# A change to a kernel

A Trainium2 kernel in raw Bass. Each change is traced through the code before it is run; then its result is given, and at the end why.

## The inputs

From the reference program:

~~~python
kernel_name = 'mk_conv_preact_d4_conv_nchw16_r4_758e38'
~~~

The reference program's inputs, by name, type and shape:

~~~text
x: float32 [8, 16, 128, 128]
L0_conv_weights: float32 [16, 16, 3, 3]
L0_conv_biases: float32 [16]
L2_conv_weight: float32 [16, 16, 3, 3]
L3_conv_K: float32 [3, 3, 16, 16]
~~~

## The kernel

This version passes the check below. Parts that the changes do not touch are left out, as marked.

~~~python
import concourse.bass as bass
import numpy as np
from concourse import mybir
from contextlib import ExitStack
B, C, H, W = 8, 16, 128, 128
G = 8
GC = C // G
EPS = 1e-5
TAPS = 3
WIN = 8
OUT_ROWS = WIN - TAPS + 1
NBLK = -(-H // OUT_ROWS)
LAST_ROW = H + 1 - WIN
OP = OUT_ROWS * C
FULL = (NBLK - 1) * OUT_ROWS
SPLIT_G = [(0, 4), (4, 4), (8, 4), (12, 4), (16, 4), (20, 2)]
NG = len(SPLIT_G)
# ... lines 18 to 61 left out
def at(per, b, n=0):
    return b * per + n
def wait(eng, sem, value):
    if isinstance(value, int) and value <= 0:
        return
    eng.wait_ge(sem, value)
# ... lines 68 to 71 left out
def build(nc, x, w0, b0, w2, w3, consts, y, rows_dram):
    x1_dram = nc.dram_tensor("x1_dram", (B, H, C, W), mybir.dt.float32, kind="Internal").ap()
    f32, f32r = mybir.dt.float32, mybir.dt.float32r
    ALU, ACT, AX = mybir.AluOpType, mybir.ActivationFunctionType, mybir.AxisListType
    ctx = ExitStack()
    with ctx:
# ... lines 78 to 81 left out
        def sem(name):
            return ctx.enter_context(nc.semaphore(name))
# ... lines 84 to 103 left out
        class Conv:
            def __init__(self, name, weights, stat, d=None):
# ... lines 106 to 118 left out
                self.s_win = sem(f"win_{name}_loaded")
                self.s_stat = sem(f"stat_{name}_ready")
# ... lines 121 to 123 left out
                self.s_fix = sem(f"win_{name}_fixed")
                self.s_w = sem(f"w_{name}_ready")
                self.s_dh = sem(f"dh_{name}_ready")
                self.s_dl = sem(f"dl_{name}_ready")
                self.s_acc = sem(f"acc_{name}_ready")
                self.s_out = sem(f"out_{name}_ready")
                self.s_chain = sem(f"chain_{name}")
        class Lodger:
            def __init__(self, name, own, win, d, out, w):
                self.name, self.base, self.stat = name, own.base, own.stat
                self.win, self.d, self.out, self.w, self.scaled = win.win, d.d, out.out, w.w, w.scaled
                self.col = sb(f"col_{name}", [128, 16])
                self.mv = sb(f"mv_{name}", [128, 2, 2])
                self.bn = sb(f"bn_{name}", [128, NBLK // 3 + 1, 6])
                self.s_win = own.s_win
                self.s_stat, self.s_sum, self.s_ve, self.s_sd = own.s_stat, own.s_sum, own.s_ve, own.s_sd
                self.s_fix, self.s_w, self.s_dh, self.s_dl = own.s_fix, own.s_w, own.s_dh, own.s_dl
                self.s_acc, self.s_out, self.s_chain = own.s_acc, own.s_out, own.s_chain
# ... lines 142 to 147 stand in the diff
        x2 = sb("x2", [H, C, W])
        DN = sb("DN", [H, C, W])
        DS = sb("DS", [H, C, W])
# ... lines 151 to 155 left out
        tC = sb("tC", [128, 6, G])
        pick = sb("pick", [128, 2, G])
# ... lines 158 to 173 left out
        s_x1st = sem("x1_stored")
        s_x1_pool = sem("x1_rows_0_loaded_by_pool")
        sB_bn, sB_sum, sB_ve, sB_sd = (sem(f"rows_B_{n}") for n in ("stat", "sum", "var", "sqrt"))
        sC_bn, sC_sum, sC_ve, sC_sd = (sem(f"rows_C_{n}") for n in ("stat", "sum", "var", "sqrt"))
# ... lines 178 to 194 left out
        s_x2 = sem("x2_ready")
        s_ycol = sem("y_column_ready")
        s_y = sem("y_stored")
# ... lines 198 to 203 stand in the diff
        ON_SP, ON_ACT, ON_POOL = 0, 1, 2
# ... lines 205 to 213 stand in the diff
        n_y = OUT_ROWS + 1
        n_x1st = NG + 1
        n_xd = WIN + 2
        def is_int(b, n):
            return isinstance(b, int) and b == n
# ... lines 219 to 233 stand in the diff
            elif c is cA2 or c is cA and is_int(b, 3):
                eng.wait_ge(cA.s_acc, NG * (b - 1))
            elif not (c is cA0 or c is cA and is_int(b, 1)):
                wait(eng, c.s_acc, at(NG, b))
# ... lines 238 to 242 left out
        def load_x_rows(sp, b):
            win = A_of(b).win
            sp.wait_ge(cA.s_dl, NG * (b - 1) if is_int(b, 2) or is_int(b, 3) else at(NG, b))
            done = s_x_2 if is_int(b, 2) else cA.s_win
            for r in range(WIN):
                sp.dma_start(win[C * r:C * (r + 1), 1:NBLK - 1, :],
                             by_row(x, b, window_row(1) + r, NBLK - 2)).then_inc(done, 16)
            for k in (0, NBLK - 1):
                h0 = window_row(k)
                lo, hi = max(h0, 0), min(h0 + WIN, H)
                sp.dma_start(win[(lo - h0) * C:(hi - h0) * C, k, :],
                             x[bass.ds(b, 1), :, lo:hi, :].rearrange("b c h w -> (b h) c w")).then_inc(done, 16)
        def load_x(eng, b, queue):
            win = A_of(b).win
            eng.wait_ge(s_zero, b + 1)
            for g in range(NG):
                k0, kn = SPLIT_G[g]
                for k in range(k0, k0 + kn):
                    if k % 3 == queue:
                        h0 = window_row(k)
                        lo, hi = max(h0, 0), min(h0 + WIN, H)
                        eng.dma_start(win[(lo - h0) * C:(hi - h0) * C, k, :],
                                      x[bass.ds(b, 1), :, lo:hi, :].rearrange("b c h w -> (b h) c w"))\
                            .then_inc((s_x01p if queue == ON_POOL else s_x01)[b][g], 16)
        def rows_from_windows(eng, g, queue):
            eng.wait_ge(cA.s_out, g + 1)
            k0, kn = SPLIT_G[g]
            out = cA0.out
            for k in range(k0, k0 + kn):
                if k % 3 == queue and k < NBLK - 1:
                    eng.dma_start(x1[OUT_ROWS * k:OUT_ROWS * (k + 1), :, :], out[:, k, :])\
                        .then_inc(s_x1_pool if queue == ON_POOL else s_x1, 16)
                elif k % 3 == queue:
                    first_row = FULL - (LAST_ROW + 1)
                    eng.dma_start(x1[FULL:H, :, :], out[first_row * C:OP, k, :]).then_inc(s_x1, 16)
        def store_x1(sp, b, g):
            sp.wait_ge(cA.s_out, at(NG, b, g + 1))
            k0, kn = SPLIT_G[g]
# ... lines 281 to 286 left out
            if g == NG - 1:
                first = FULL - (LAST_ROW + 1)
                sp.dma_start(x1_dram[bass.ds(b, 1), FULL:H, :, :].rearrange("b h c w -> (b h c) w"),
                             out[first * C:OP, NBLK - 1, :]).then_inc(s_x1st, 16)
        def load_x1(sp, b):
# ... lines 292 to 294 left out
            sp.wait_ge(s_x1st, at(16 * n_x1st, b))
# ... lines 296 to 306 left out
        def store_x2(sp, b, ch):
            sp.wait_ge(s_x2, at(NCHK, b, ch + 1))
            cs = slice(NMAT * ch, NMAT * (ch + 1))
            sp.dma_start(rows_dram[1:H + 1, cs, :], x2[:, cs, :]).then_inc(s_xs, 16)
        def store_x2_edges(sp, b):
            sp.wait_ge(s_x2, at(NCHK, b, NCHK))
            sp.dma_start(rows_dram[0:1, :, :], x2[H - 1:H, :, :]).then_inc(s_xs, 16)
            sp.dma_start(rows_dram[H + 1:H + 2, :, :], x2[0:1, :, :]).then_inc(s_xs, 16)
        def load_x2(sp, b, g):
            if g == 0:
                wait(sp, cC.s_dl, at(NG, b))
                if is_int(b, 0):
                    sp.wait_ge(cA.s_dl, 3 * NG)
                sp.wait_ge(s_xs, at(16 * n_xs, b, 16 * n_xs))
            k0, kn = SPLIT_G[g]
# ... lines 322 to 325 left out
            sp.dma_start(cC.win[:, k0:k0 + regular, :], windows(OUT_ROWS * k0, regular)).then_inc(cC.s_win, 16)
            if regular < kn:
                sp.dma_start(cC.win[:, NBLK - 1:NBLK, :], windows(LAST_ROW + 1, 1)).then_inc(cC.s_win, 16)
        def windows_from_windows(sp, b):
            sp.wait_ge(cC.s_out, at(NG, b, NG))
            wait(sp, cD.s_dl, at(NG, b))
            o, w, last = cC.out, cD.win, NBLK - 1
            above = window_row(last) - OUT_ROWS * (last - 1)
            below = OUT_ROWS * last - (LAST_ROW + 1)
            sp.dma_start(w[C:C + OP, :, :], o[:, :, :]).then_inc(cD.s_win, 16)
            sp.dma_start(w[0:C, 1:last, :], o[OP - C:OP, 0:last - 1, :]).then_inc(cD.s_win, 16)
            sp.dma_start(w[0:C, last, :], o[above * C:(above + 1) * C, last - 1, :]).then_inc(cD.s_win, 16)
            sp.dma_start(w[(WIN - 1) * C:, 0:last - 1, :], o[0:C, 1:last, :]).then_inc(cD.s_win, 16)
            sp.dma_start(w[(WIN - 1) * C:, last - 1, :], o[below * C:(below + 1) * C, last, :])\
                .then_inc(cD.s_win, 16)
# ... lines 341 to 348 stand in the diff
                a0, a1 = max(k0, 1), min(k1, last)
                sp.dma_start(w[0:C, a0:a1, :], o[OP - C:OP, a0 - 1:a1 - 1, :]).then_inc(s, 16)
                b1 = min(k1, last - 1)
                sp.dma_start(w[(WIN - 1) * C:, k0:b1, :], o[0:C, k0 + 1:b1 + 1, :]).then_inc(s, 16)
            above = window_row(last) - OUT_ROWS * (last - 1)
            below = OUT_ROWS * last - (LAST_ROW + 1)
            sp.dma_start(w[0:C, last, :], o[above * C:(above + 1) * C, last - 1, :]).then_inc(s_tail[-1], 16)
            sp.dma_start(w[(WIN - 1) * C:, last - 1, :], o[below * C:(below + 1) * C, last, :])\
                .then_inc(s_tail[-1], 16)
# ... lines 358 to 364 stand in the diff
            for r in range(OUT_ROWS):
# ... lines 366 to 384 stand in the diff
            if nxt:
                load_x1(sp, i + 1)
            if is_int(i, 1):
                store_x1(sp, 3, 3)
            if has_C:
# ... lines 390 to 398 left out
            if is_int(i, 0):
                for g in range(4):
                    store_x1(sp, 2, g)
            store_x2(sp, i, 0)
            store_x2(sp, i, 1)
# ... lines 404 to 410 stand in the diff
                store_x1(sp, i + 3, 0)
                store_x1(sp, i + 3, 1)
            if has_A and not is_int(i, 0):
# ... lines 414 to 432 left out
        class Chain:
            def __init__(self, eng, s, per, b, done=0):
                self.eng, self.s, self.per, self.b, self.n = eng, s, per, b, done
            def __call__(self, ins):
                self.n += 1
                ins.then_inc(self.s, 1)
                self.eng.wait_ge(self.s, at(self.per, self.b, self.n))
        MEAN, NEG, VE, SD, T1, T2, INV, OUTB, DEV, ADD, SPARE, PART, SUM = 0, 1, 2, 3, 4, 5, 6, 7, 8, 10, 12, 13, 14
        def col(c, j, n=1, rows=128):
            return c.col[0:rows, j:j + n]
# ... lines 443 to 448 left out
        def shares(dve, link, c, b, main, last):
            rows, j = (OP, 2) if is_D(c) else (128, 0)
            link(dve.tensor_tensor(col(c, PART, rows=rows), last, share[0:rows, j + 1:j + 2], ALU.mult))
            dve.scalar_tensor_tensor(col(c, SUM, rows=rows), main, share[0:rows, j:j + 1],
                                     col(c, PART, rows=rows), ALU.mult, ALU.add).then_inc(c.s_stat, 1)
        def win_stats_1(dve, c, b, *parts):
            last = NBLK // 3
            rows, src = (OP, C_of(b).out) if is_D(c) else (128, c.win)
            per = SPLIT_G[0][1]
            for part in parts:
                if c is cA2 and part == 0:
                    dve.wait_ge(s_x_2, 16 * n_xd)
                elif c is cA and not is_int(b, 1) and part == 0:
                    dve.wait_ge(cA.s_win, at(16 * n_xd, b, -2 * 16 * n_xd))
                for j in (range(3), range(3, 6), range(6, last))[part]:
                    if is_D(c):
                        dve.wait_ge(cC.s_out, at(NG, b, (3 * j + 2) // per + 1))
                    elif is_int(b, 0) or is_int(b, 1):
                        for g in range(3 * j // per, (3 * j + 2) // per + 1):
                            dve.wait_ge(s_x01[b][g], 16 * (SPLIT_G[g][1] - on_pool(*SPLIT_G[g])))
                            dve.wait_ge(s_x01p[b][g], 16 * on_pool(*SPLIT_G[g]))
                    dve.bn_stats(c.bn[0:rows, j, :], src[:, 3 * j:3 * j + 3, :])
                if part == 2:
                    link = Chain(dve, c.s_chain, NWIN, b)
                    link(dve.bn_stats(c.bn[0:rows, last, :], src[:, NBLK - 1, :]))
                    dve.memset(col(c, SPARE), 0.0)
                    dve.bn_aggr(c.mv[0:rows, 0, :], c.bn[0:rows, 0:last, :])
                    link(dve.bn_aggr(c.mv[0:rows, 1, :], c.bn[0:rows, last, :]))
                    shares(dve, link, c, b, c.mv[0:rows, 0, 0:1], c.mv[0:rows, 1, 0:1])
                    assert link.n == NWIN_1
        def win_stats_2(dve, c, b):
            link = Chain(dve, c.s_chain, NWIN, b, NWIN_1)
            rows = OP if is_D(c) else 128
# ... lines 482 to 492 left out
            elif is_D(c):
                dve.wait_ge(cD.s_win, at(16 * n_x3, b, 16 * n_x3))
            first = dve.tensor_scalar(c.win[:, 0, :], c.win[:, 0, :], edge_keep[:, 0:1], col(c, ADD),
                                      ALU.mult, ALU.add)
            if is_tail(c, b):
                first.then_inc(s_first, 1)
# ... lines 499 to 502 left out
            if is_tail(c, b):
                dve.wait_ge(s_first, 1)
                dve.memset(col(c, SPARE), 0.0).then_inc(c.s_fix, 1)
            else:
                last_window(dve, c).then_inc(c.s_fix, 1)
            assert link.n == NWIN_1 + NWIN_2
        def last_window(dve, c):
            return dve.tensor_scalar(c.win[:, NBLK - 1, :], c.win[:, NBLK - 1, :], edge_keep[:, 1:2],
                                     col(c, ADD + 1), ALU.mult, ALU.add)
        def win_stats_3(dve, c, b):
            dve.wait_ge(c.s_sum, at(2, b, 2))
            dve.tensor_scalar(col(c, VE), misc_ps[:, c.stat + 1:c.stat + 2], EPS, None, ALU.add)\
                .then_inc(c.s_ve, 1)
        def win_stats_4(dve, c, b):
            link = Chain(dve, c.s_chain, NWIN, b, NWIN_1 + NWIN_2)
            dve.wait_ge(c.s_sd, at(1, b, 1))
            newton(dve, link, col(c, INV), col(c, VE), col(c, SD), col(c, T1), col(c, T2))
# ... lines 520 to 526 stand in the diff
                .then_inc(c.s_w, 1)
        def low_parts(dve, c, b, g):
            k0, kn = SPLIT_G[g]
            dve.wait_ge(c.s_dh, at(NG, b, g + 1))
            dve.scalar_tensor_tensor(c.d[:, 1, k0:k0 + kn, 1:W + 1], c.win[:, k0:k0 + kn, :], col(c, MEAN),
                                     c.d[:, 0, k0:k0 + kn, 1:W + 1].bitcast(f32),
                                     ALU.subtract, ALU.subtract).then_inc(c.s_dl, 1)
        def low_parts_pool(pool, c, b, g):
            k0, kn = SPLIT_G[g]
            pool.wait_ge(c.s_dh, at(NG, b, g + 1))
            pool.tensor_tensor(c.d[:, 1, k0:k0 + kn, 1:W + 1], c.win[:, k0:k0 + kn, :],
                               c.d[:, 0, k0:k0 + kn, 1:W + 1].bitcast(f32), ALU.subtract).then_inc(c.s_dl, 1)
        def high_parts(act, c, b, g):
            k0, kn = SPLIT_G[g]
            if is_D(c):
                if isinstance(b, int) and b + 4 >= B:
                    act.wait_ge(cA.s_acc, NG * B)
                else:
                    act.wait_ge(cA.s_acc, at(NG, b + 4, g + 1))
            if is_tail(c, b) and g == 2:
                act.wait_ge(s_tail[1], 16 * n_tail[1])
            if is_tail(c, b) and g == 4:
                act.wait_ge(s_tail[2], 16 * n_tail[2])
            if is_tail(c, b) and g == 5:
# ... lines 551 to 561 stand in the diff
                ins = act.activation(c.win[:, k0:k0 + kn, :], c.win[:, k0:k0 + kn, :], ACT.Identity,
                                     bias=col(c, NEG))
            ins.then_inc(c.s_dh, 1)
        def win_mean(pe, c, b):
            rows = OP if is_D(c) else 128
            pe.wait_ge(c.s_stat, at(2, b, 1))
            pe.matmul(misc_ps[:, c.stat:c.stat + 1], same_group[0:rows, :], col(c, SUM, rows=rows),
                      start=True, stop=True).then_inc(c.s_sum, 1)
        def win_var(pe, c, b):
            rows = OP if is_D(c) else 128
            pe.wait_ge(c.s_stat, at(2, b, 2))
            pe.matmul(misc_ps[:, c.stat + 1:c.stat + 2], same_group[0:rows, :], col(c, SUM, rows=rows),
                      start=True, stop=True).then_inc(c.s_sum, 1)
# ... lines 575 to 580 left out
        def row_stats_2(dve, link, st, dev, s_bn, s_sum, at_col, t, b):
# ... lines 582 to 592 left out
            dve.tensor_tensor(sq, sq, halves[:, :, 2], ALU.add).then_inc(s_bn, 1)
        def row_stats_3(dve, link, s_sum, s_ve, at_col, t, b):
# ... lines 595 to 598 left out
            dve.tensor_scalar(t[:, 2, :], t[:, 4, :], EPS, None, ALU.add).then_inc(s_ve, 1)
# ... lines 600 to 615 left out
        def row_mean_C(pe, b):
            row_mean(pe, stC, sC_bn, sC_sum, M_ROWC, b)
        def row_var_C(pe, b):
            row_var(pe, devC, sC_bn, sC_sum, M_ROWC, b)
        def conv_before(c, b):
# ... lines 621 to 627 stand in the diff
            if g == 0:
                pe.wait_ge(c.s_w, at(1, b, 1))
            pe.wait_ge(c.s_dl, at(NG, b, g + 1))
            if is_C(c):
                pe.wait_ge(s_pad, at(NG, b, g + 1))
            if g >= 2:
                pe.wait_ge(c.s_out, at(NG, b, g - 1))
            elif conv_before(c, b) is not None:
                other, image = conv_before(c, b)
                pe.wait_ge(other.s_out, at(NG, image, NG - 1 + g))
            n = 0
            for dx in range(TAPS):
                for wp, dp in ((0, 0), (0, 1), (1, 0)):
                    ins = pe.matmul(conv_ps[g % 2][0:OP, 0:kn, :], c.w[:, wp, dx * OP:(dx + 1) * OP],
                                    c.d[:, dp, k0:k0 + kn, dx:dx + W], start=n == 0, stop=n == 8)
                    n += 1
            ins.then_inc(c.s_acc, 1)
        def conv_out(act, c, b, g):
            k0, kn = SPLIT_G[g]
            act.wait_ge(c.s_acc, at(NG, b, g + 1))
            if g == 0:
                if c is cA2:
                    act.wait_ge(s_x1, x1_moved(1))
                    act.wait_ge(s_x1_pool, 16 * n_x1_pool)
                elif c is cA and not is_int(b, 1):
# ... lines 653 to 659 stand in the diff
                if c is cD:
                    wait(act, s_y, at(16 * n_y, b))
            wn = W - 1 if is_D(c) else W
            act.activation(c.out[:, k0:k0 + kn, 0:wn], conv_ps[g % 2][0:OP, 0:kn, 0:wn], ACT.Identity,
                           bias=col(c, OUTB, rows=OP)).then_inc(c.s_out, 1)
        def copy_column(pool, out, in_):
            p, *n = out.shape
            ones = ones_all[0:p, 0:int(np.prod(n))]
            if len(n) == 3:
                ones = ones.rearrange("p (a k o) -> p a k o", a=n[0], o=1)
            else:
                ones = ones.unsqueeze(2)
# ... lines 672 to 679 stand in the diff
            return SEGS * r + j + 1
        per_z = SEGS * ROUNDS
        per_zh = (STEPS - 1) * ROUNDS
        KEEP_Q = (3, 4, 5, 6, 7, 8)
        def groups_at(part, *slots, first=0):
            return {q: (part, first + n) for n, q in enumerate(slots)}
        D_SLOTS, C_SLOTS, A_SLOTS = (1, 2, 3, 5, 6, 7), (9, 10, 11, 13, 14, 15), (17, 18, 19, 21, 22, 23)
        FILL = {
            "start": {**groups_at("A2", 4, 6, 8, 10, 12, 14), **groups_at("A", 17, 19, 21, 23)},
# ... lines 689 to 697 stand in the diff
        def filler(i, q):
            part, g = FILL[kind_of(i)].get(q, (None, None))
            if part is None:
                return None
            b = {"D": i - 2, "C": i - 1, "A": i + 3, "A2": 2, "A3": 3}[part]
            return {"D": cD, "C": cC, "A": cA, "A2": cA2, "A3": cA}[part], b, g
        def pe_slot(pe, b, q):
            s, r, j = place(q)
            ch = 2 * r + s
            if j == 0:
                pe.wait_ge(s_DS, at(NCHK, b, ch + 1))
                wait(pe, s_x2, at(NCHK, b, ch - 1 if r else s - 1))
# ... lines 710 to 732 left out
        def pe_norm_T(pe, b, ch, out=None):
            pe.wait_ge(s_DN, at(NCHK, b, ch + 1))
            if out is None:
                out = spare_ps
                wait(pe, s_Ta, at(NCHK, b, ch))
# ... lines 738 to 752 left out
        def pe_cycle(pe, i, has_D, has_C, has_A, nxt, load):
            for q in range(SLOTS):
# ... lines 755 to 771 left out
                if has_A and q == 14:
                    win_var(pe, cA, i + 3)
                if nxt and q == 16:
                    pe_norm_T(pe, i + 1, 3)
                if nxt and q == 19:
# ... lines 777 to 802 stand in the diff
        def win_sqrt(act, c, b):
            act_sqrt(act, c.s_ve, c.s_sd, col(c, SD), col(c, VE), b)
# ... lines 805 to 816 left out
        def act_cycle(act, i, has_D, has_C, has_A, nxt, load):
            for q in range(SLOTS):
# ... lines 819 to 828 left out
                if is_int(i, 0) and q == 2:
                    win_sqrt(act, cA2, 2)
                if is_int(i, 0) and q in (1, 2, 3, 5, 7, 9):
                    high_parts(act, cA2, 2, (1, 2, 3, 5, 7, 9).index(q))
                if has_A and q == 14:
# ... lines 834 to 865 stand in the diff
        def dve_slot(dve, b, q):
            s, r, j = place(q)
            if j < STEPS - 1:
                dve.wait_ge(s_zh[s], at(per_zh, b, (STEPS - 1) * r + j + 1))
                dve.scalar_tensor_tensor(zl[s][:, :, :], z[s][:, :, :], ROOT[j], zh[s][:, :, :].bitcast(f32),
                                         ALU.mult, ALU.subtract).then_inc(s_zl[s], 1)
# ... lines 872 to 903 left out
        def dve_x2_scale(dve, b):
            if not is_int(b, 0):
                dve.wait_ge(s_x2, at(NCHK, b))
            dve.wait_ge(s_chainB, at(NROW_B, b, NROW_B))
            dve.tensor_scalar(sx[:, :], tB[:, 4, :], -float(2 ** STEPS), None, ALU.mult)
        def dve_rows_C_mean(dve, b):
# ... lines 910 to 925 stand in the diff
            row_stats_2(dve, link, stB, devB, sB_bn, sB_sum, M_ROWB, tB, b)
            return link
# ... lines 928 to 933 left out
        def stationary(dve, c, dy):
# ... lines 935 to 937 left out
            dve.tensor_tensor(
# ... lines 939 to 941 left out
                ALU.mult).then_inc(s_toep, 1)
            dve.wait_ge(s_toep, n)
            if dy:
                dve.tensor_tensor(base, base, tmp, ALU.add).then_inc(s_toep, 1)
                dve.wait_ge(s_toep, n + 1)
        def dve_cycle(dve, i, has_D, has_C, has_A, nxt, load):
            for q in range(SLOTS):
# ... lines 949 to 1007 left out
                if has_A and q == 15:
                    win_stats_4(dve, cA, i + 3)
                    win_weights(dve, cA, i + 3)
                if nxt and q == 17:
                    dve_abs(dve, i + 1, 3)
# ... lines 1013 to 1034 stand in the diff
                    dve.wait_ge(s_x2, at(NCHK, i, NCHK))
        def dve_end(dve):
# ... lines 1037 to 1059 stand in the diff
            if not is_int(b, 0):
                pool.wait_ge(s_z[ch % 2], at(per_z, b - 1, n_z(ch // 2, 0)))
            gs = slice(ch * NMAT // GC, (ch + 1) * NMAT // GC)
# ... lines 1063 to 1067 left out
        def pool_DS(pool, b, ch):
# ... lines 1069 to 1071 left out
            pool.tensor_tensor(DS[:, cs, :], DN[:, cs, :], scl[:, 1, cs].unsqueeze(2).broadcast_to([128, NMAT, 128]),
                               ALU.mult).then_inc(s_DS, 1)
        def pool_pads(pool, b, *groups):
            for g in groups:
                k0, kn = SPLIT_G[g]
                pool.wait_ge(cC.s_dl, at(NG, b, g + 1))
                d = cC.d[:, :, k0:k0 + kn, :]
                copy_column(pool, d[:, :, :, 0:1], d[:, :, :, W:W + 1].bitcast(f32))
                copy_column(pool, d[:, :, :, W + 1:W + 2], d[:, :, :, 1:2].bitcast(f32)).then_inc(s_pad, 1)
        def pool_cycle(pool, i, has_D, has_C, has_A, nxt, load):
# ... lines 1082 to 1102 left out
                pool_DN(pool, i + 1, 3)
            if has_C:
                pool_pads(pool, i - 1, 5)
# ... lines 1106 to 1112 stand in the diff
                low_parts_pool(pool, cA, i + 3, 3)
                low_parts_pool(pool, cA, i + 3, 4)
            if nxt:
                pool_DS(pool, i + 1, 0)
                pool_DS(pool, i + 1, 1)
            if has_A:
                low_parts_pool(pool, cA, i + 3, 5)
# ... lines 1120 to 1126 stand in the diff
            cycle(eng, 0, False, False, True, True, True)
            cycle(eng, 1, False, True, True, True, True)
            with eng.Fori(2, B - 4) as i:
                cycle(eng, i, True, True, True, True, True)
            cycle(eng, B - 4, True, True, True, True, False)
# ... lines 1132 to 1134 left out
        def load_taps(sp, c):
            sp.dma_start(c.compact[:, :, :, :].rearrange("p y x c -> p (y x c)"),
                         bass.AP(tensor=c.weights.tensor, offset=c.weights.offset,
                                 ap=[[0, WIN], [TAPS * TAPS * C, C], [1, TAPS * TAPS * C]]))\
                .then_inc(s_wld if c is cA else s_wrest, 16)
        @block.sync
        def _(sp):
# ... lines 1142 to 1146 left out
            sp.dma_start(bias[:, :], bass.AP(tensor=b0.tensor, offset=b0.offset,
                                             ap=[[0, OUT_ROWS], [1, C], [1, 1]])).then_inc(s_wrest, 16)
            load_x(sp, 1, ON_SP)
            load_x_rows(sp, 2)
            for g in range(NG):
                rows_from_windows(sp, g, ON_SP)
            load_x_rows(sp, 3)
            for g in range(NG):
                store_x1(sp, 1, g)
# ... lines 1156 to 1166 stand in the diff
        def _(pool):
            load_x(pool, 0, ON_POOL)
            pool.memset(ones_mean[:, :], 1.0 / (GC * W)).then_inc(s_init, 1)
            pool.memset(ones_var[:, :], 1.0 / (GC * H * W)).then_inc(s_init, 1)
            pool.memset(ones_all[:, :], 1.0).then_inc(s_init, 1)
            for c in (cA, cA0):
                pool.memset(c.d[:, :, :, 0:1].bitcast(f32), 0.0).then_inc(s_init, 1)
                pool.memset(c.d[:, :, :, W + 1:W + 2].bitcast(f32), 0.0).then_inc(s_init, 1)
            load_x(pool, 1, ON_POOL)
            for g in range(NG):
                rows_from_windows(pool, g, ON_POOL)
            for ch in range(NCHK):
                pool_DN(pool, 0, ch)
# ... lines 1180 to 1191 stand in the diff
            load_x(act, 1, ON_ACT)
            win_sqrt(act, cA0, 0)
            for g in range(NG):
                high_parts(act, cA0, 0, g)
# ... lines 1196 to 1227 left out
        def _(dve):
            for c in (cA0, cA, cD):
                dve.memset(c.win[:, 0, :], 0.0)
                dve.memset(c.win[:, NBLK - 1, :], 0.0).then_inc(s_zero, 1)
# ... lines 1232 to 1296 left out
~~~

## The check

Each version is built for the chip and then run in the instruction-level simulator with its race detector on. The run must end, and the outputs must be finite and agree with the reference within bounds. A version can fail by a data race, a semaphore race, a deadlock, NaN or inf, wrong values, a read of memory that it has not written, or a refusal by the build. The simulator fills memory that was never written with NaN and refuses most reads of bytes that still belong to an earlier tile.

## Change 1, to the kernel above

~~~diff
--- before.py
+++ after.py
@@ -142,6 +142,8 @@
         cA, cC = Conv("A", w0, M_A), Conv("C", w2, None)
         cD = Conv("D", w3, M_D, cA.d)
         cA0, cA2 = Lodger("A0", cA, cC, cC, cC, cC), Lodger("A2", cA, cC, cC, cC, cC)
+        cC7 = Lodger("C7", cC, cC, cC, cA, cC)
+        cD7 = Lodger("D7", cD, cA, cA, cC, cA)
         s_pad = sem("pad_C_ready")
         bias = sb("bias", [OP, 1])
         x1 = sb("x1", [H, C, W])
@@ -198,6 +200,7 @@
         s_yrow = sem("y_last_row_stored")
         s_y_sp = sem("last_y_stored_by_sp")
         s_y_pool = sem("y_stored_by_pool")
+        s_y_act = sem("last_y_stored_by_act")
         s_first, s_last = sem("first_window_fixed"), sem("last_window_fixed")
         s_tail = [sem(f"last_win_D{p}_loaded") for p in range(3)]
         block = ctx.enter_context(nc.Block())
@@ -205,9 +208,6 @@
         def on_pool(k0, kn):
             return sum(k % 3 == ON_POOL for k in range(k0, k0 + kn))
         n_x1_pool = on_pool(0, NBLK)
-        SP_Y, POOL_Y = (0, 2, 4, 5), (1, 3)
-        def windows_of(groups):
-            return sum(SPLIT_G[g][1] for g in groups)
         n_xs = NCHK + 2
         n_x2 = NG + 1
         n_x3 = 5
@@ -219,15 +219,15 @@
         def A_of(b):
             return cA0 if is_int(b, 0) else cA2 if is_int(b, 2) else cA
         def C_of(b):
-            return cC
+            return cC7 if is_int(b, B - 1) else cC
         def D_of(b):
-            return cD
+            return cD7 if is_int(b, B - 1) else cD
         def is_A(c):
             return c in (cA, cA0, cA2)
         def is_C(c):
-            return c is cC
+            return c in (cC, cC7)
         def is_D(c):
-            return c is cD
+            return c in (cD, cD7)
         def conv_done(eng, c, b):
             if is_int(b, 0) and is_C(c):
                 eng.wait_ge(cA.s_acc, 3 * NG)
@@ -341,8 +341,8 @@
         TAIL = [(k0, k1, min(k1 // SPLIT_G[0][1] + 1, NG)) for k0, k1 in ((0, 9), (9, 18), (18, NBLK))]
         n_tail = [3, 3, 5]
         def windows_from_windows_last(sp):
-            o, w, last = cC.out, cD.win, NBLK - 1
-            sp.wait_ge(cD.s_dl, NG * (B - 1))
+            o, w, last = cC7.out, cD7.win, NBLK - 1
+            sp.wait_ge(cA.s_dl, NG * B)
             for (k0, k1, groups), s in zip(TAIL, s_tail):
                 sp.wait_ge(cC.s_out, at(NG, B - 1, groups))
                 sp.dma_start(w[C:C + OP, k0:k1, :], o[:, k0:k1, :]).then_inc(s, 16)
@@ -358,7 +358,7 @@
         def y_rows(b, lo, hi):
             return y[bass.ds(b, 1), :, lo:hi, :].rearrange("b c h w -> (b h) c w")
         def store_y_last_row(sp, b):
-            sp.dma_start(y_rows(b, H - 1, H), cC.out[OP - C:OP, NBLK - 1, :]).then_inc(s_yrow, 16)
+            sp.dma_start(y_rows(b, H - 1, H), C_of(b).out[OP - C:OP, NBLK - 1, :]).then_inc(s_yrow, 16)
         def store_y_rows(sp, b):
             sp.wait_ge(cD.s_out, at(NG, b, NG))
             sp.wait_ge(s_ycol, at(1, b, 1))
@@ -366,19 +366,18 @@
                 sp.dma_start(by_row(y, b, r, NBLK - 1), cD.out[C * r:C * (r + 1), 0:NBLK - 1, :]).then_inc(s_y, 16)
             first = FULL - (LAST_ROW + 1)
             sp.dma_start(y_rows(b, FULL, H - 1), cD.out[first * C:OP - C, NBLK - 1, :]).then_inc(s_y, 16)
-        def store_y(sp, b, groups, done):
-            def rows(lo, hi):
-                return y_rows(b, lo, hi)
-            wait(sp, s_ycol, at(1, b, 1))
-            for g in groups:
-                k0, kn = SPLIT_G[g]
-                wait(sp, cD.s_out, at(NG, b, g + 1))
-                for k in reversed(range(k0, k0 + kn)):
-                    if k < NBLK - 1:
-                        sp.dma_start(rows(OUT_ROWS * k, OUT_ROWS * (k + 1)), cD.out[:, k, :]).then_inc(done, 16)
-                    else:
-                        first = FULL - (LAST_ROW + 1)
-                        sp.dma_start(rows(FULL, H - 1), cD.out[first * C:OP - C, k, :]).then_inc(done, 16)
+        def store_y(eng, b, g, queue, done):
+            if g == 0:
+                eng.wait_ge(s_ycol, b + 1)
+            eng.wait_ge(cD.s_out, at(NG, b, g + 1))
+            k0, kn = SPLIT_G[g]
+            out = D_of(b).out
+            for k in range(k0, k0 + kn):
+                if k % 3 == queue and k < NBLK - 1:
+                    eng.dma_start(y_rows(b, OUT_ROWS * k, OUT_ROWS * (k + 1)), out[:, k, :]).then_inc(done, 16)
+                elif k % 3 == queue:
+                    first = FULL - (LAST_ROW + 1)
+                    eng.dma_start(y_rows(b, FULL, H - 1), out[first * C:OP - C, k, :]).then_inc(done, 16)
         def sp_cycle(sp, i, has_D, has_C, has_A, nxt, load):
             if is_int(i, 0):
                 keep_x1(sp, i)
@@ -404,7 +403,7 @@
             if is_int(i, 0):
                 store_x1(sp, 2, 4)
                 store_x1(sp, 2, 5)
-            if has_C and not (is_int(i, B - 1) and LAST_C < NG):
+            if has_C and not is_int(i, B - 1):
                 windows_from_windows(sp, i - 1)
                 store_y_last_row(sp, i - 1)
             if has_A:
@@ -520,7 +519,10 @@
         def win_weights(dve, c, b):
             conv_weights(dve, Chain(dve, c.s_chain, NWIN, b, NWIN - 2), c, b, col(c, INV))
         def conv_weights(dve, link, c, b, inv):
-            conv_done(dve, c, b)
+            if c is cD7:
+                dve.wait_ge(cA.s_acc, NG * B)
+            else:
+                conv_done(dve, c, b)
             link(dve.scalar_tensor_tensor(c.scaled[:, :], c.base[:, :], inv, residual, ALU.mult, ALU.add))
             link(dve.tensor_copy(c.w[:, 0, :], c.scaled[:, :]))
             dve.tensor_tensor(c.w[:, 1, :], c.scaled[:, :], c.w[:, 0, :].bitcast(f32), ALU.subtract)\
@@ -551,11 +553,14 @@
                 act.wait_ge(s_last, 1)
             if g == 0:
                 act.wait_ge(c.s_fix, at(1, b, 1))
-                conv_done(act, c, b)
+                if c is not cD7:
+                    conv_done(act, c, b)
                 if c is cA:
                     wait(act, cD.s_acc, at(NG, b, -4 * NG))
                 if is_C(c):
                     act.wait_ge(c.s_win, at(16 * n_x2, b, 16 * n_x2))
+            if c is cD7:
+                act.wait_ge(cD.s_acc, at(NG, b, g + 1 - NG))
             ins = act.activation(c.d[:, 0, k0:k0 + kn, 1:W + 1], c.win[:, k0:k0 + kn, :], ACT.Identity,
                                  bias=col(c, NEG))
             if low_by_pool(c, b):
@@ -621,7 +626,13 @@
             if is_A(c):
                 return None if is_int(b, 0) else (cC, b - 4) if not isinstance(b, int) or b >= 4 else (cA, b - 1)
             if is_C(c):
+                if is_int(b, B - 1):
+                    return cC, b - 1
                 return (cA, 3) if is_int(b, 0) else (cD, b - 1)
+            if is_int(b, B - 2):
+                return cC, b + 1
+            if is_int(b, B - 1):
+                return cD, b - 1
             return (cA, b + 4) if not isinstance(b, int) or b + 4 < B else (cC, b)
         def conv_group(pe, c, b, g):
             k0, kn = SPLIT_G[g]
@@ -653,7 +664,9 @@
                     act.wait_ge(s_x1st, at(16 * n_x1st, b, -16 * n_x1st))
                 if is_C(c) and is_int(b, 0):
                     act.wait_ge(s_x1st, 16 * n_x1st * 2)
-                if c is cC:
+                if c is cC7:
+                    act.wait_ge(s_x1st, 16 * n_x1st * (B - 1))
+                if c is cC or c is cD7:
                     wait(act, cD.s_win, at(16 * n_x3, b))
                     wait(act, s_ycol, at(1, b))
                     wait(act, s_yrow, at(16, b))
@@ -672,8 +685,13 @@
             return pool.tensor_tensor(out, in_, ones, ALU.mult)
         def y_column(pool, i):
             pool.wait_ge(cC.s_out, at(NG, i, NG))
-            wait(pool, s_y, at(16 * n_y, i))
-            copy_column(pool, cD.out[:, :, W - 1:W], cC.out[:, :, W - 1:W]).then_inc(s_ycol, 1)
+            if is_int(i, B - 1):
+                pool.wait_ge(cD.s_stat, 2 * i - 1)
+                pool.wait_ge(cD.s_win, 16 * n_x3 * i)
+                pool.wait_ge(s_yrow, 16 * i)
+            else:
+                wait(pool, s_y, at(16 * n_y, i))
+            copy_column(pool, D_of(i).out[:, :, W - 1:W], C_of(i).out[:, :, W - 1:W]).then_inc(s_ycol, 1)
         def place(q):
             return q % 2, q // (2 * SEGS), (q // 2) % SEGS
         def n_z(r, j):
@@ -689,9 +707,9 @@
             "second": {**groups_at("A3", 2, 5, first=4), **groups_at("C", *C_SLOTS), **groups_at("A", *A_SLOTS)},
             "full": {**groups_at("D", *D_SLOTS), **groups_at("C", *C_SLOTS), **groups_at("A", *A_SLOTS)},
             "late": {**groups_at("D", *D_SLOTS), **groups_at("C", 9, 11, 13, 15, 17, 19)},
-            "last": {**groups_at("D", *D_SLOTS), **groups_at("C", 9, 11, 13, 15, 17, 19)},
+            "last": {**groups_at("D", 1, 3, 5, 7, 10, 13), **groups_at("C", 16, 20)},
         }
-        LAST_C = NG
+        LAST_C = 2
         def kind_of(i):
             return {0: "start", 1: "second", B - 3: "late", B - 2: "late", B - 1: "last"}.get(i, "full") \
                 if isinstance(i, int) else "full"
@@ -777,26 +795,34 @@
                     pe_norm_sums(pe, i + 1)
                 if nxt and q == 20:
                     pe_norm_spread(pe, i + 1)
-                if has_C and q == 22:
+                if has_C and not is_int(i, B - 1) and q == 22:
                     win_mean(pe, cD, i - 1)
-                if has_C and q == 23:
+                if has_C and not is_int(i, B - 1) and q == 23:
                     win_var(pe, cD, i - 1)
                 pe_slot(pe, i, q)
                 pe_filler(pe, i, q)
         def pe_end(pe):
             i = B - 1
+            for g in range(LAST_C, NG):
+                conv_group(pe, cC, i - 1, g)
+                if g == LAST_C:
+                    row_mean_C(pe, i)
+                if g == LAST_C + 1:
+                    row_var_C(pe, i)
+            for g in range(NG):
+                conv_group(pe, cC7, i, g)
+                if g == 0:
+                    win_mean(pe, cD, i - 1)
+                if g == 3:
+                    win_var(pe, cD, i - 1)
             for g in range(NG):
                 conv_group(pe, cD, i - 1, g)
                 if g == 0:
-                    row_mean_C(pe, i)
-                if g == 1:
-                    row_var_C(pe, i)
-            for g in range(NG):
-                conv_group(pe, cC, i, g)
-            win_mean(pe, cD, i)
-            win_var(pe, cD, i)
-            for g in range(NG):
-                conv_group(pe, cD, i, g)
+                    win_mean(pe, cD7, i)
+                if g == 2:
+                    win_var(pe, cD7, i)
+            for g in range(NG):
+                conv_group(pe, cD7, i, g)
         def act_sqrt(act, s_ve, s_sd, out, in_, b):
             act.wait_ge(s_ve, at(1, b, 1))
             act.activation(out, in_, ACT.Sqrt).then_inc(s_sd, 1)
@@ -834,32 +860,52 @@
                     win_sqrt(act, cA, i + 3)
                 if nxt and q == 17:
                     act_sqrt(act, sB_ve, sB_sd, tB[:, 3, :], tB[:, 2, :], i + 1)
-                if has_C and q == 22:
+                if has_C and not is_int(i, B - 1) and q == 22:
                     high_parts(act, cD, i - 1, 0)
-                if has_C and q == 23:
+                if has_C and not is_int(i, B - 1) and q == 23:
                     win_sqrt(act, cD, i - 1)
                     high_parts(act, cD, i - 1, 1)
         def act_end(act):
             i = B - 1
-            conv_out(act, cD, i - 1, 0)
+            for g in range(LAST_C, NG):
+                conv_out(act, cC, i - 1, g)
+                if g == LAST_C + 1:
+                    act_sqrt(act, sC_ve, sC_sd, tC[:, 3, :], tC[:, 2, :], i)
+            for g in range(3):
+                high_parts(act, cC7, i, g)
+            conv_out(act, cC7, i, 0)
+            high_parts(act, cC7, i, 3)
+            conv_out(act, cC7, i, 1)
+            high_parts(act, cC7, i, 4)
+            high_parts(act, cC7, i, 5)
+            conv_out(act, cC7, i, 2)
+            high_parts(act, cD, i - 1, 0)
+            conv_out(act, cC7, i, 3)
+            win_sqrt(act, cD, i - 1)
+            high_parts(act, cD, i - 1, 1)
+            conv_out(act, cC7, i, 4)
             high_parts(act, cD, i - 1, 2)
             high_parts(act, cD, i - 1, 3)
-            conv_out(act, cD, i - 1, 1)
+            conv_out(act, cC7, i, 5)
             high_parts(act, cD, i - 1, 4)
             high_parts(act, cD, i - 1, 5)
-            act_sqrt(act, sC_ve, sC_sd, tC[:, 3, :], tC[:, 2, :], i)
+            conv_out(act, cD, i - 1, 0)
+            conv_out(act, cD, i - 1, 1)
+            high_parts(act, cD7, i, 0)
+            high_parts(act, cD7, i, 1)
             conv_out(act, cD, i - 1, 2)
-            for g in range(3, NG):
-                conv_out(act, cD, i - 1, g)
-                high_parts(act, cC, i, 2 * g - 6)
-                high_parts(act, cC, i, 2 * g - 5)
-            for g in range(NG):
-                conv_out(act, cC, i, g)
-            win_sqrt(act, cD, i)
-            for g in range(NG):
-                high_parts(act, cD, i, g)
-            for g in range(NG):
-                conv_out(act, cD, i, g)
+            win_sqrt(act, cD7, i)
+            high_parts(act, cD7, i, 2)
+            conv_out(act, cD, i - 1, 3)
+            high_parts(act, cD7, i, 3)
+            conv_out(act, cD, i - 1, 4)
+            high_parts(act, cD7, i, 4)
+            conv_out(act, cD, i - 1, 5)
+            high_parts(act, cD7, i, 5)
+            for g in range(NG):
+                conv_out(act, cD7, i, g)
+                store_y(act, i, g, ON_ACT, s_y_act)
+            act.wait_ge(s_y_act, 16 * sum(k % 3 == ON_ACT for k in range(NBLK)))
         NROW_B = NROW + 1
         perN = 3
         perRC = NROW + 7
@@ -910,16 +956,17 @@
             link = Chain(dve, s_chainC, perRC, b)
             row_stats_2(dve, link, stC, devC, sC_bn, sC_sum, M_ROWC, tC, b)
             link(dve.tensor_tensor(pick[:, 0, :], tC[:, 0, :], onehot, ALU.mult))
-            link(dve.tensor_reduce(col(cC, MEAN), pick[:, 0, :], AX.X, ALU.add))
-            dve.tensor_scalar(col(cC, NEG), col(cC, MEAN), -1.0, None, ALU.mult).then_inc(cC.s_fix, 1)
-            link(dve.tensor_copy(col(cC, OUTB), col(cC, MEAN)))
+            c = C_of(b)
+            link(dve.tensor_reduce(col(c, MEAN), pick[:, 0, :], AX.X, ALU.add))
+            dve.tensor_scalar(col(c, NEG), col(c, MEAN), -1.0, None, ALU.mult).then_inc(c.s_fix, 1)
+            link(dve.tensor_copy(col(c, OUTB), col(c, MEAN)))
             return link
         def dve_rows_C_scale(dve, link, b):
             row_stats_4(dve, link, sC_sd, tC, b)
             link(dve.tensor_tensor(pick[:, 1, :], tC[:, 1, :], onehot, ALU.mult))
-            link(dve.tensor_reduce(col(cC, INV), pick[:, 1, :], AX.X, ALU.add))
+            link(dve.tensor_reduce(col(C_of(b), INV), pick[:, 1, :], AX.X, ALU.add))
         def dve_rows_C_weights(dve, link, b):
-            conv_weights(dve, link, cC, b, col(cC, INV))
+            conv_weights(dve, link, C_of(b), b, col(C_of(b), INV))
             assert link.n == perRC, link.n
         def dve_rows_B_mean(dve, b):
             link = Chain(dve, s_chainB, NROW_B, b)
@@ -1013,22 +1060,22 @@
                     dve_rows_B_end(dve, link_B, i + 1)
                 if nxt and q == 18:
                     dve_norm_top(dve, i + 1)
-                if has_C and q == 18:
+                if has_C and not is_int(i, B - 1) and q == 18:
                     win_stats_1(dve, cD, i - 1, 0)
                 if nxt and q == 19:
                     dve_norm_scale(dve, i + 1)
-                if has_C and q == 19:
+                if has_C and not is_int(i, B - 1) and q == 19:
                     win_stats_1(dve, cD, i - 1, 1)
-                if has_C and q == 20:
+                if has_C and not is_int(i, B - 1) and q == 20:
                     win_stats_1(dve, cD, i - 1, 2)
                 if q == 20:
                     dve.wait_ge(s_x2, at(NCHK, i, 2))
                     row_stats_1(dve, x2, stC, sC_bn, 0)
-                if has_C and q == 21:
+                if has_C and not is_int(i, B - 1) and q == 21:
                     win_stats_2(dve, cD, i - 1)
-                if has_C and q == 22:
+                if has_C and not is_int(i, B - 1) and q == 22:
                     win_stats_3(dve, cD, i - 1)
-                if has_C and q == 23:
+                if has_C and not is_int(i, B - 1) and q == 23:
                     win_stats_4(dve, cD, i - 1)
                     win_weights(dve, cD, i - 1)
                 if q == 23:
@@ -1037,23 +1084,32 @@
             i = B - 1
             row_stats_1(dve, x2, stC, sC_bn, 1)
             link_C = dve_rows_C_mean(dve, i)
+            win_stats_1(dve, cD, i - 1, 0)
             row_stats_3(dve, link_C, sC_sum, sC_ve, M_ROWC, tC, i)
             dve_rows_C_scale(dve, link_C, i)
+            win_stats_1(dve, cD, i - 1, 1)
             dve_rows_C_weights(dve, link_C, i)
-            for g in range(NG):
-                low_parts(dve, cC, i, g)
-            win_stats_1(dve, cD, i, 0, 1, 2)
-            win_stats_2(dve, cD, i)
-            win_stats_3(dve, cD, i)
-            win_stats_4(dve, cD, i)
-            win_weights(dve, cD, i)
+            win_stats_1(dve, cD, i - 1, 2)
+            for g in range(NG):
+                low_parts(dve, cC7, i, g)
+            win_stats_2(dve, cD, i - 1)
+            win_stats_1(dve, cD7, i, 0)
+            win_stats_3(dve, cD, i - 1)
+            win_stats_4(dve, cD, i - 1)
+            win_weights(dve, cD, i - 1)
+            win_stats_1(dve, cD7, i, 1, 2)
+            win_stats_2(dve, cD7, i)
+            win_stats_3(dve, cD7, i)
+            win_stats_4(dve, cD7, i)
+            win_weights(dve, cD7, i)
+            dve.wait_ge(cD.s_dl, NG * i)
             for g in range(NG):
                 if g == 4:
                     dve.wait_ge(s_tail[2], 16 * n_tail[2])
-                    last_window(dve, cD).then_inc(s_last, 1)
+                    last_window(dve, cD7).then_inc(s_last, 1)
                 if g == 5:
                     dve.wait_ge(s_last, 1)
-                low_parts(dve, cD, i, g)
+                low_parts(dve, cD7, i, g)
         def pool_DN(pool, b, ch):
             if ch == 0:
                 pool.wait_ge(sB_bn, at(2, b, 2))
@@ -1106,7 +1162,7 @@
             if has_A:
                 low_parts_pool(pool, cA, i + 3, 0)
                 low_parts_pool(pool, cA, i + 3, 1)
-            if has_C:
+            if has_C and not is_int(i, B - 1):
                 y_column(pool, i - 1)
             if has_A:
                 low_parts_pool(pool, cA, i + 3, 2)
@@ -1120,7 +1176,7 @@
             if nxt:
                 pool_DS(pool, i + 1, 2)
                 pool_DS(pool, i + 1, 3)
-            if has_C:
+            if has_C and not is_int(i, B - 1):
                 low_parts_pool(pool, cD, i - 1, 0)
                 low_parts_pool(pool, cD, i - 1, 1)
         def cycles(eng, cycle):
@@ -1156,11 +1212,15 @@
             cycles(sp, sp_cycle)
             for g in range(NG):
                 load_x2(sp, B - 1, g)
+            windows_from_windows(sp, B - 2)
+            store_y_last_row(sp, B - 2)
+            windows_from_windows_last(sp)
             store_y_rows(sp, B - 2)
-            windows_from_windows_last(sp)
-            store_y_last_row(sp, B - 1)
-            store_y(sp, B - 1, SP_Y, s_y_sp)
-            sp.wait_ge(s_y_sp, 16 * windows_of(SP_Y))
+            for g in range(NG):
+                store_y(sp, B - 1, g, ON_SP, s_y_sp)
+                if g == 0:
+                    store_y_last_row(sp, B - 1)
+            sp.wait_ge(s_y_sp, 16 * sum(k % 3 == ON_SP for k in range(NBLK)))
             sp.wait_ge(s_y, 16 * n_y * (B - 1))
             sp.wait_ge(s_yrow, 16 * B)
         @block.gpsimd
@@ -1180,12 +1240,14 @@
             for ch in range(NCHK):
                 pool_DS(pool, 0, ch)
             cycles(pool, pool_cycle)
-            for g in range(2, NG):
+            y_column(pool, B - 2)
+            pool_pads(pool, B - 1, 0, 1, 2, 3, 4, 5)
+            for g in range(NG):
                 low_parts_pool(pool, cD, B - 2, g)
-            pool_pads(pool, B - 1, 0, 1, 2, 3, 4, 5)
             y_column(pool, B - 1)
-            store_y(pool, B - 1, POOL_Y, s_y_pool)
-            pool.wait_ge(s_y_pool, 16 * windows_of(POOL_Y))
+            for g in range(NG):
+                store_y(pool, B - 1, g, ON_POOL, s_y_pool)
+            pool.wait_ge(s_y_pool, 16 * on_pool(0, NBLK))
         @block.scalar
         def _(act):
             load_x(act, 0, ON_ACT)
~~~

### Trace

1. Hunks in order:
- New `cC7` (window, d, w of cC; out of cA) and `cD7` (window, d, w of cA; out of cC), each with its own col, mv, bn.
- Semaphore `s_y_act`; `SP_Y`, `POOL_Y`, `windows_of` go.
- `C_of`, `D_of`, `is_C`, `is_D` learn the lodgers.
- `windows_from_windows_last` reads cC7.out, writes cD7.win, waits `cA.s_dl`.
- `store_y_last_row` and `store_y` use `C_of`/`D_of`; three queues by `k % 3`.
- `conv_weights`, `high_parts`, `conv_before`, `conv_out`, `y_column` get last-image waits.
- FILL "last" and `LAST_C = 2`.
- The ends of PE, ACT, DVE, SP and Pool are reordered; work for D image 6 leaves cycle 7.

2. Names and space. Every attribute that the new calls use on a lodger (`base, stat, win, d, out, w, scaled, col, mv, bn` and the semaphores) is set in `Lodger`. Growth per lodger is 64 + 16 + 8·6·4 = 272 bytes, 544 in all. The total cannot be formed, but the growth is small. No remaining line names `SP_Y` or `windows_of` in print.

3. Does the cA.out loan clobber x1 stores? conv_out for cC7 waits `s_x1st` for 16·7·7 = 784. The cA wait `at(16 * n_x1st, b, -16 * n_x1st)` shows that images 1..b-1 make 112 each, so 784 means images 1..7 are stored. It is the full count, so no partial DMA meets it.

4. Does the cC.out loan clobber image 6? Its readers are five window DMAs, the last-row DMA, the DVE statistics and y_column(6). conv_out(cD7) waits `cD.s_win` ≥ 560 (7 images of 5), `s_ycol` ≥ 7 and `s_yrow` ≥ 112. The DVE reads precede `cD.s_stat` 13, on which cD7's weights depend through DVE order.

Pool's y_column(7) writes column 127 and waits `cD.s_stat` ≥ 2·7−1 = 13, `s_win` ≥ 560 and `s_yrow` ≥ 112. That count 13 is the first `shares` increment of image 6, after all its bn_stats. y_column(6) precedes on Pool, ahead of the pads of C7, whose `s_pad` increments lead through PE's C7 matmuls and ACT's conv_out to the `cC.s_out` 48 that y_column(7) waits for; only write-after-read is involved. conv_out writes columns 0..126, so the two writers of cD7.out are disjoint.

5. Does cA.win come free? `windows_from_windows_last` waits `cA.s_dl` ≥ 48, that is every low part of A, which follows the in-place ACT writes. The edge rows that no DMA writes hold finite old values, and `edge_keep` with `ADD` rewrites them; window geometry is the same for A and D. Pieces: group 2 (windows 8..11) waits s_tail[1] for 48, groups 4 and 5 wait s_tail[2] for 80. Group 5 also waits `s_last`, incremented by `last_window(dve, cD7)`.

6. Does cD7 overwrite d (cA.d, shared with cD) under D6's convolution? ACT waits `cD.s_acc` ≥ 42+g+1−6 = 37+g, which is D6's group g finished; that matmul group reads only its own windows. For g=0 this is 37, for g=5 it is 42. The low part follows `s_dh`, so it is covered as well. DVE waits `cD.s_dl` ≥ 42 before its own increments, so Pool's and DVE's increments of that semaphore cannot mix.

7. Weights. cC7 shares cC.w: `conv_done` gives `cC.s_acc` ≥ 42, all of C6. cD7 takes cA.w and waits `cA.s_acc` ≥ 48. Columns MEAN, NEG, INV, OUTB of cC7 are written by `dve_rows_C_mean/scale` under `C_of(b)`, so conv_out of C6 still reads cC's own OUTB.

8. PSUM banks. PE order is D5, C6 (0,1 in cycle 7), C6 2..5, C7, D6, D7. conv_before: C6→(cD,5), C7→(cC,6), D6→(cC,7), D7→(cD,6). D6 group 0 waits cC.s_out ≥ 42+5 = 47, C7's group 4, the last user of bank 0; group 1 waits 48. D5→(cC,5) is right.

misc_ps: win_mean for D6 waits s_stat 13, after DVE's row reads; win_var waits 14, after win_stats_2's read; win_mean for D7 waits 15, after win_stats_3 of D6. At each of these the following DVE read waits `s_sum`, so no PE write meets a DVE read.

9. Deadlock through the ends. PE C6 g2 needs s_out 37 and g3 needs 38, from ACT conv_outs in cycle 7. Does ACT issue both? The PE slots are now 16 and 20; ACT's filler lines are left out, so its lag is not visible. Up to slot 23 there are three slots of slack.

DVE: row_stats_2 waits row_mean (PE after g2), then win_stats_1(D6,0) needs s_out 36+3 = 39, ACT's conv_out g2. row_stats_3 waits row_var after g3. ACT blocks in act_sqrt after g3, which DVE reaches without more of ACT. Part 1 needs 41 (g4), weights need s_acc 42, part 2 needs 42. All advance.

10. C7: ACT high 0..2, conv_out 0. PE g0 needs low 0 and pad 0; Pool's y_column(6) needs s_out 42 and `s_y` of images 0..5, then the pads. PE win_mean(D6) needs 13, already given before the low parts. PE g3 is followed by win_var, which needs DVE's win_stats_2 after low part 5, hence ACT high 5, which comes after conv_out 1 only. win_stats_2 needs s_sum and s_win 560; SP issues those DMAs after load_x2(7), waiting s_out 42 and cD.s_dl 36.

ACT's high D6 0 needs s_fix 7 and comes after conv_out 2; DVE's part 0 of D7 needs 45, conv_out 2. win_sqrt(D6) follows conv_out 3; win_stats_3 needs win_var. No cycle.

11. D6 and D7: PE g0 needs D6 weights and Pool's low part, then win_mean(D7) needs s_stat 15, and so s_out 48, which ACT gave before conv_out(cD,6,0). ACT high D7 0 needs s_fix 8 from win_stats_2, which needs win_mean after g0. win_var follows g2, which needs s_out 37. win_sqrt follows conv_out 2. ACT's store_y waits s_ycol 8, which Pool gives after low part 5 of D6. SP's store_y_rows(6) needs s_out 42, which ACT reaches.

12. Stores: windows k%3 give SP 8 (k=21 included), ACT 7, Pool 7. Final waits are 128, 112 and 112; `s_y` is 16·7·7 and `s_yrow` 128. Rows 0..125, 126 and 127 do not overlap. SP's last-row store for 7 follows its wait on cC.s_out 48.

13. Left out: `is_tail`, `low_by_pool`, ACT's filler. If `is_tail` named cD alone, win_stats_2 would wait for s_win 640 for ever; the printed lines use `is_D` in its neighbourhood, and nothing printed shows that fault.

14. Weighing: no printed line gives a race, a hang or a stale value. The riskiest new access is the write of cC.out for cD7, closed by the waits on `cD.s_win`, `s_ycol`, `s_yrow` and, for Pool, `cD.s_stat`. The remaining risk is a hang through left-out lines. The forecast is a pass.

Verdict before the run: it passes the check (chance of passing: 80 in 100).

### Result

The version passed the check. It also gave the right result on a Trainium2 chip.

## Why change 1 passed

A near version failed with a semaphore race:

~~~text
SemaphoreRace: SP (I-669) increments semaphore 203:y_last_row_stored from 112 to 128 and is not ordered after Pool (I-1175)'s wait for it >= 112, which can be met by SP (I-653) (incremented it to 112) and also by this update: on hardware the wait may pass after either.
~~~

From that version to this one:

~~~diff
--- before.py
+++ after.py
@@ -1103,4 +1103,5 @@
             win_stats_4(dve, cD7, i)
             win_weights(dve, cD7, i)
+            dve.wait_ge(cD.s_dl, NG * i)
             for g in range(NG):
                 if g == 4:
@@ -1215,8 +1216,9 @@
             store_y_last_row(sp, B - 2)
             windows_from_windows_last(sp)
-            store_y_last_row(sp, B - 1)
             store_y_rows(sp, B - 2)
             for g in range(NG):
                 store_y(sp, B - 1, g, ON_SP, s_y_sp)
+                if g == 0:
+                    store_y_last_row(sp, B - 1)
             sp.wait_ge(s_y_sp, 16 * sum(k % 3 == ON_SP for k in range(NBLK)))
             sp.wait_ge(s_y, 16 * n_y * (B - 1))
~~~

The near version broke on `s_yrow`, shared by the last-row stores of images 6 and 7. Pool's `y_column(pool, B - 1)` runs `pool.wait_ge(s_yrow, 16 * i)`, that is 112, before it writes column 127 of `cC.out`, which image 6's last-row DMA reads. ACT's first `conv_out` of `cD7` waits for 112 as well.

In the near version SP issued `store_y_last_row(sp, B - 1)` straight after `windows_from_windows_last(sp)`. Nothing SP had waited for follows Pool's wait, or the increment to 112 which that wait counts. The message says the first: I-669 takes the semaphore from 112 to 128 and is not ordered after Pool's I-1175. Likely I-653 is image 6's store and I-669 image 7's.

In this version the store stands after `store_y` of group 0, which runs `eng.wait_ge(s_ycol, b + 1)`, value 8. Only `y_column(7)` gives that, behind Pool's wait. The same call waits `cD.s_out` for 43, which ACT gives behind its own wait. Both waits are thus ordered before the last increment. The other changed line, `dve.wait_ge(cD.s_dl, NG * i)`, acts on a different semaphore that the message does not name.

The rule comes from the message. The Trainium skill's DMA page gives the chip side: two DMAs in flight on one semaphore can fill a count early. The near version was not run on a chip in what is shown.

The trace in hindsight. The forecast was right. Step 5 is loose: in `high_parts` only group 4 waits for `s_tail[2]`, and group 5 waits for `s_last`, which DVE raises after its own wait for `s_tail[2]`. But the order that decides the case is missing. Step 4 lists Pool's wait `s_yrow` ≥ 112, and step 12 only totals `s_yrow` 128 and notes that the store for 7 "follows its wait on cC.s_out 48". That wait alone also precedes the failing store in the near version, so it does not separate the two. Separating waits are `s_ycol` 8 and `cD.s_out` 43 inside `store_y` of group 0, among others; step 11 met `s_ycol` 8 for ACT's stores only.

Step 9's slot slack and step 13 on `is_tail` rested on left-out lines; the pass settles both doubts for the simulator, and the chip run gave the right result.

To carry over. When a change moves a DMA that increments a semaphore on which another engine waits for a lower value, check that the issuing queue first waits on something which that engine signals after its wait, or on something that follows the increments which that wait counts. Waiting for the data that the DMA reads does not by itself order the increment.
